# A change to a kernel

A Trainium2 kernel in raw Bass. Each change is traced through the code before it is run; then its result is given, and at the end why.

## The inputs

From the reference program:

~~~python
kernel_name = 'mk_adj_preln_d2_adj_512_130db9'
_drawn_inputs = setup_inputs
def setup_inputs(seed: int = 0):
    np.random.seed(seed)
    _w = jnp.asarray
    def _rec_inputs():
        import jax
        import jax.numpy as jnp
        _gk = jax.random.key(seed)
        x = 7.22e-05 + 1 * jax.random.normal(jax.random.fold_in(_gk, 1), (64, 256, 512), jnp.float32)
        _a = jax.random.bernoulli(jax.random.fold_in(_gk, 2), 0.125, (64, 256, 256))
        _a = jnp.logical_or(_a, jnp.swapaxes(_a, -1, -2))
        _a = jnp.logical_or(_a, jnp.eye(256, dtype=bool))
        _af = _a.astype(jnp.float32)
        _af = _af * jax.random.uniform(jax.random.fold_in(_gk, 3), (64, 256, 256), jnp.float32, 0.05, 1)
        adj = _af
        return x, adj
    x, adj = _rec_inputs()
    def _L0_gnn_setup():
        import jax, jax.numpy as jnp
        import numpy as np
        B, N, D = (8, 2048, 512)
        key = jax.random.key(seed)
        ks = jax.random.split(key, 8)
        scale = 0.5 / np.sqrt(D)
        x = jax.random.normal(ks[0], (B, N, D), dtype=jnp.float32)
        adj = jax.random.uniform(ks[1], (B, N, N), dtype=jnp.float32)
        Wq_w = jax.random.normal(ks[2], (D, D), dtype=jnp.float32) * scale
        Wk_w = jax.random.normal(ks[3], (D, D), dtype=jnp.float32) * scale
        Wv_w = jax.random.normal(ks[4], (D, D), dtype=jnp.float32) * scale
        Wq_b = jnp.zeros((D,), dtype=jnp.float32)
        Wk_b = jnp.zeros((D,), dtype=jnp.float32)
        Wv_b = jnp.zeros((D,), dtype=jnp.float32)
        return {'x': x, 'adj': adj, 'Wq_w': Wq_w, 'Wq_b': Wq_b, 'Wk_w': Wk_w, 'Wk_b': Wk_b, 'Wv_w': Wv_w, 'Wv_b': Wv_b}
    _L0_gnn_all = _L0_gnn_setup()
    _L0_gnn_in = {k: v for k, v in _L0_gnn_all.items() if k in ('Wq_w', 'Wq_b', 'Wk_w', 'Wk_b', 'Wv_w', 'Wv_b', )}
    del _L0_gnn_all
    def _L1_gnn_setup():
        import jax, jax.numpy as jnp
        import numpy as np
        EPS = 1e-06
        key = jax.random.key(seed)
        k1, k2, k3 = jax.random.split(key, 3)
        B, N, F, O = (8, 4096, 512, 512)
        x = jax.random.normal(k1, (B, N, F), dtype=jnp.float32)
        adj = jax.random.uniform(k2, (B, N, N), dtype=jnp.float32)
        W = jax.random.normal(k3, (O, 2 * F), dtype=jnp.float32) * (1.0 / np.sqrt(2 * F))
        return {'x': x, 'adj': adj, 'W': W}
    _L1_gnn_all = _L1_gnn_setup()
    _L1_gnn_in = {k: v for k, v in _L1_gnn_all.items() if k in ('W', )}
    del _L1_gnn_all
    return {
        "x": x,
        "adj": adj,
        "L0_gnn_Wq_w": _L0_gnn_in["Wq_w"],
        "L0_gnn_Wq_b": _L0_gnn_in["Wq_b"],
        "L0_gnn_Wk_w": _L0_gnn_in["Wk_w"],
        "L0_gnn_Wk_b": _L0_gnn_in["Wk_b"],
        "L0_gnn_Wv_w": _L0_gnn_in["Wv_w"],
        "L0_gnn_Wv_b": _L0_gnn_in["Wv_b"],
        "L1_gnn_W": _L1_gnn_in["W"],
    }
def setup_inputs(seed=0):
    import zlib
    import numpy as np
    out = dict(_drawn_inputs(seed))
    spreads = {'L0_gnn_Wq_b': (0.0, 0.1), 'L0_gnn_Wk_b': (0.0, 0.1), 'L0_gnn_Wv_b': (0.0, 0.1)}
    factors = {}
    for name, (base, spread) in spreads.items():
        noise = np.random.default_rng([zlib.crc32(name.encode()), seed]).standard_normal(out[name].shape)
        drawn = base * np.exp(spread * noise) if base else spread * noise
        out[name] = jnp.asarray(drawn.astype(out[name].dtype))
    for name, factor in factors.items():
        out[name] = (out[name] * factor).astype(out[name].dtype)
    return out
~~~

## The kernel

This version passes the check below.

~~~python
from contextlib import ExitStack
import concourse.bass as bass
from concourse import mybir
F32 = mybir.dt.float32
F32R = mybir.dt.float32r
I32 = mybir.dt.int32
ALU = mybir.AluOpType
ACT = mybir.ActivationFunctionType
AX_X = mybir.AxisListType.X
P = 128
LN_EPS = 1e-5
DEG_EPS = 1e-6
L0_BANK, L1_BANK, TR_BANK = 0, 4, 6
def gnn_layers(nc, x, x_t, adj, adj_t, wq, bq, wk, bk, wv_t, bv, w1_t, out):
    graphs, nodes, dim = x.shape
    G = 2
    PAIRS = graphs // G
    NT = nodes // P
    T = G * NT
    DT = dim // P
    N = T * P
    assert graphs % G == 0 and PAIRS >= 4 and NT == 2 and T == 4 and DT == 4 and dim == 512
    x_d = x.rearrange("(i g) (t p) d -> i p (g t) d", g=G, p=P)
    adj_d = adj.rearrange("(i g) (t p) j -> i p (g t) j", g=G, p=P)
    adjT_d = adj_t.rearrange("(i g) (t p) n -> i p (g t) n", g=G, p=P)
    xT_d = x_t.rearrange("(i g) (c p) n -> i g p c n", g=G, p=P)
    out_d = out.rearrange("(i g) (t p) d -> i (g t) p d", g=G, p=P)
    norms_d = nc.dram_tensor("norms", (P, 2 * T), F32, kind="Internal").ap()
    with ExitStack() as ctx:
        def sb(name, shape, dt=F32):
            return ctx.enter_context(nc.sbuf_tensor(name, shape, dt))
        def sem(name):
            return ctx.enter_context(nc.semaphore(name))
        n_h, n_l = sb("n_h", [P, DT, dim], F32R), sb("n_l", [P, DT, dim], F32R)
        wv_h, wv_l = sb("wv_h", [P, DT, dim], F32R), sb("wv_l", [P, DT, dim], F32R)
        wa_h, wa_l = sb("wa_h", [P, DT, dim], F32R), sb("wa_l", [P, DT, dim], F32R)
        wb_h, wb_l = sb("wb_h", [P, DT, dim], F32R), sb("wb_l", [P, DT, dim], F32R)
        hT_h, hT_l = sb("hT_h", [P, DT, N], F32R), sb("hT_l", [P, DT, N], F32R)
        gT_h, gT_l = sb("gT_h", [P, DT, N], F32R), sb("gT_l", [P, DT, N], F32R)
        kz_h, kz_l = sb("kz_h", [P, 4, 512], F32R), sb("kz_l", [P, 4, 512], F32R)
        v_h, v_l = sb("v_h", [P, T, dim], F32R), sb("v_l", [P, T, dim], F32R)
        w_h, w_l = sb("w_h", [P, G, NT, nodes], F32R), sb("w_l", [P, G, NT, nodes], F32R)
        at_h, at_l = sb("at_h", [P, T, nodes], F32R), sb("at_l", [P, T, nodes], F32R)
        x_in = sb("x_in", [P, T, dim])
        xb = sb("xb", [P, T, dim])
        x1 = sb("x1", [P, T, dim])
        h = sb("h", [P, T, dim])
        xT = sb("xT", [P, DT, N])
        y = sb("y", [P, dim])
        shared = sb("shared", [P, T * nodes])
        adj_in = shared[:, :].rearrange("p (t j) -> p t j", t=T)
        norms = shared[:, :].rearrange("q (p k) -> q k p", k=2 * T)
        adjT = sb("adjT", [P, T, nodes])
        sum_h, sum_l = sb("sum_h", [P, G, nodes], F32R), sb("sum_l", [P, G, nodes], F32R)
        w = sb("w", [P, G, NT, nodes])
        wb_parts = w[:, :, :, :].rearrange("p g t n -> p g (t n)")
        shared_w = shared[:, :].rearrange("p (t o) -> p t o", o=dim)
        weight_pieces = [((wv_h, wv_l), slice(0, DT), wv_t, xT[:, :, :]),
                         ((wa_h, wa_l), slice(0, 2), w1_t[0:dim], shared_w),
                         ((wa_h, wa_l), slice(2, DT), w1_t[0:dim], wb_parts),
                         ((wb_h, wb_l), slice(0, DT), w1_t[dim:2 * dim], x1[:, :, :])]
        PIECES = len(weight_pieces)
        ident = sb("ident", [P, P])
        diagonal = sb("diagonal", [P, P], I32)
        ones = sb("ones", [P, 2], F32R)
        minus_half = sb("minus_half", [P, NT])
        bv_b = sb("bv_b", [P, dim])
        u_b = sb("u_b", [P, dim])
        bq_c, bk_c = sb("bq_c", [P, DT]), sb("bk_c", [P, DT])
        kp_bias = sb("kp_bias", [P, DT])
        bqk = sb("bqk", [P, 1])
        key_bias = sb("key_bias", [P, T])
        stats = [sb(f"stats{n}", [P, T, 6]) for n in range(2)]
        mean_var = [sb(f"mean_var{n}", [P, T, 2]) for n in range(2)]
        var_eps = [sb(f"var_eps{n}", [P, T]) for n in range(2)]
        mean_sum = [sb(f"mean_sum{n}", [P, T]) for n in range(2)]
        rs = [sb(f"rs{n}", [P, 2, T]) for n in range(2)]
        half_rstd = [sb(f"half_rstd{n}", [P, T]) for n in range(2)]
        deg, deg_inv = sb("deg", [P, T]), sb("deg_inv", [P, T])
        sums, sum_inv = sb("sums", [P, T]), sb("sum_inv", [P, T])
        bank = [ctx.enter_context(nc.psum_tensor(f"bank{b}", [P, 512], F32)) for b in range(8)]
        wqk_loaded = [sem(f"wqk_loaded{o}") for o in range(DT)]
        bias_loaded, bv_loaded = sem("bias_loaded"), sem("bv_loaded")
        weight_loaded = [sem(f"weight_loaded{n}") for n in range(PIECES)]
        consts, ident_zero, ident_done = sem("consts"), sem("ident_zero"), sem("ident_done")
        diagonal_done = sem("diagonal_done")
        parts_done, setup_psum = sem("parts_done"), sem("setup_psum")
        n_high, n_split = sem("n_high"), sem("n_split")
        u_done, bias_columns_done = sem("u_done"), sem("bias_columns_done")
        weight_high, weight_split = sem("weight_high"), sem("weight_split")
        x_loaded, adj_loaded, adjT_loaded = sem("x_loaded"), sem("adj_loaded"), sem("adjT_loaded")
        xT_loaded, norms_stored, norms_loaded = sem("xT_loaded"), sem("norms_stored"), sem("norms_loaded")
        out_stored = [sem(f"out_stored{t}") for t in range(T)]
        xT_scaled, xT_shifted = sem("xT_scaled"), sem("xT_shifted")
        stats_done = [sem(f"stats_done{n}") for n in range(2)]
        aggr_done = [sem(f"aggr_done{n}") for n in range(2)]
        moments_done = [sem(f"moments_done{n}") for n in range(2)]
        rstd_done = [sem(f"rstd_done{n}") for n in range(2)]
        shift_done = [sem(f"shift_done{n}") for n in range(2)]
        h_done = [sem(f"h_done{n}") for n in range(2)]
        key_bias_done, xb_done = sem("key_bias_done"), sem("xb_done")
        deg_done = sem("deg_done")
        hT_psum, hT_high, hT_split = sem("hT_psum"), sem("hT_high"), sem("hT_split")
        gT_psum, gT_high, gT_split = sem("gT_psum"), sem("gT_high"), sem("gT_split")
        at_high, at_split = sem("at_high"), sem("at_split")
        kp_psum, kp_high, kp_split = sem("kp_psum"), sem("kp_high"), sem("kp_split")
        v_psum, v_high, v_split = sem("v_psum"), sem("v_high"), sem("v_split")
        z_psum, z_high, z_split = sem("z_psum"), sem("z_high"), sem("z_split")
        score_psum, exp_done = sem("score_psum"), sem("exp_done")
        w_done, w_high, w_split, w_summed = sem("w_done"), sem("w_high"), sem("w_split"), sem("w_summed")
        sum_taken = sem("sum_taken")
        sum_high, sum_split = sem("sum_high"), sem("sum_split")
        sum_psum, sum_inv_done = sem("sum_psum"), sem("sum_inv_done")
        av_psum, x1_done = sem("av_psum"), sem("x1_done")
        ha_psum, ha_copied = sem("ha_psum"), sem("ha_copied")
        az_psum, y_done, x2_done = sem("az_psum"), sem("y_done"), sem("x2_done")
        def steps(engine, step):
            step(0, layer1=False)
            step(1)
            with engine.Fori(2, PAIRS - 1) as i:
                step(i)
            step(PAIRS - 1, more=False)
            step(PAIRS, layer0=False, more=False)
        def split_w(engine, i, g):
            engine.wait_ge(w_high, G * i + g + 1)
            engine.tensor_tensor(w_l[:, g], w[:, g], w_h[:, g].bitcast(F32), ALU.subtract).then_inc(w_split, 1)
            engine.wait_ge(w_split, G * i + g + 1)
            engine.tensor_tensor(w[:, g, 0, :], w[:, g, 0, :], w[:, g, 1, :], ALU.add).then_inc(w_summed, 1)
        block = ctx.enter_context(nc.Block())
        @block.sync
        def _(sp):
            def load_x(i):
                sp.dma_start(x_in[:, :, :], x_d[i]).then_inc(x_loaded, 16)
            def load_adjT(i):
                sp.dma_start(adjT[:, :, :], adjT_d[i]).then_inc(adjT_loaded, 16)
            def load_xT(i):
                for g in range(G):
                    sp.dma_start(xT[:, :, g * nodes:(g + 1) * nodes], xT_d[i, g]).then_inc(xT_loaded, 16)
            for o in range(DT):
                rows = slice(o * P, (o + 1) * P)
                sp.dma_start(x1[:, o, :], wq[rows]).then_inc(wqk_loaded[o], 16)
                sp.dma_start(xb[:, o, :], wk[rows]).then_inc(wqk_loaded[o], 16)
            sp.dma_start(bq_c[:, :], bq.rearrange("(t p) -> p t", p=P),
                         allow_slow_non_contiguous=True).then_inc(bias_loaded, 16)
            sp.dma_start(bk_c[:, :], bk.rearrange("(t p) -> p t", p=P),
                         allow_slow_non_contiguous=True).then_inc(bias_loaded, 16)
            load_x(0)
            sp.dma_start(bv_b[:, :], bv.rearrange("(a d) -> a d", a=1).to_broadcast([P, dim])).then_inc(bv_loaded, 16)
            load_adjT(0)
            def load_weight(n):
                _, tiles, src, place = weight_pieces[n]
                sp.dma_start(place, src.rearrange("(t p) o -> p t o", p=P)[:, tiles, :]).then_inc(weight_loaded[n], 16)
            load_weight(0)
            load_weight(1)
            sp.wait_ge(xb_done, T)
            load_x(1)
            sp.wait_ge(weight_split, 2)
            load_xT(1)
            sp.wait_ge(setup_psum, DT + 2)
            load_weight(2)
            def step(i, layer0=True, layer1=True, more=True):
                if layer1:
                    j = i - 1
                    sp.wait_ge(xT_shifted, DT * (i if layer0 else i - 1))
                    sp.dma_start(adj_in, adj_d[j]).then_inc(adj_loaded, 16)
                if layer1 and more:
                    sp.wait_ge(xb_done, T * (i + 1))
                    load_x(i + 1)
                    sp.wait_ge(hT_split, DT * (i + 1))
                    load_xT(i + 1)
                if more:
                    sp.wait_ge(shift_done[0], G * (i + 2))
                    sp.dma_start(norms_d, rs[0][:, :, :].rearrange("p k t -> p (k t)")).then_inc(norms_stored, 16)
                    sp.wait_ge(norms_stored, 16 * (i + 1))
                    sp.dma_start(shared[:, :], norms_d.rearrange("(a p) k -> a (p k)", a=1).to_broadcast([P, P * 2 * T])
                                 ).then_inc(norms_loaded, 16)
                if not layer1:
                    load_weight(3)
                if layer1:
                    for t in range(T):
                        sp.wait_ge(x2_done, T * j + t + 1)
                        sp.dma_start(out_d[j, t], (x1 if layer0 else x_in)[:, t, :]).then_inc(out_stored[t], 16)
                if more:
                    sp.wait_ge(at_split, i + 1)
                    load_adjT(i + 1)
            steps(sp, step)
            for t in range(T):
                sp.wait_ge(out_stored[t], 16 * PAIRS)
        @block.gpsimd
        def _(pool):
            pool.memset(minus_half[:, :], -0.5).then_inc(consts, 1)
            pool.memset(y[:, :], 1.0).then_inc(consts, 1)
            pool.memset(ident[:, :], 0.0).then_inc(ident_zero, 1)
            pool.wait_ge(ident_zero, 1)
            pool.affine_select(out=ident[:, :], in_=ident[:, :], compare_op=ALU.not_equal, fill=1.0,
                               base=0, pattern=[[-1, P]], channel_multiplier=1).then_inc(ident_done, 1)
            pool.wait_ge(ident_done, 1)
            pool.tensor_scalar(diagonal[:, :], ident[:, :], -1.0, None, ALU.mult).then_inc(diagonal_done, 1)
            def scale_and_shift(n, i):
                for g in range(G):
                    tiles = slice(NT * g, NT * g + NT)
                    pool.wait_ge(moments_done[n], 2 * (G * i + g + 1))
                    pool.tensor_tensor(rs[n][:, 0, tiles], var_eps[n][:, tiles], minus_half[:, :],
                                       ALU.pow).then_inc(rstd_done[n], 1)
                    pool.wait_ge(rstd_done[n], 2 * (G * i + g) + 1)
                    pool.tensor_tensor(half_rstd[n][:, tiles], rs[n][:, 0, tiles], minus_half[:, :],
                                       ALU.mult).then_inc(rstd_done[n], 1)
                    pool.wait_ge(rstd_done[n], 2 * (G * i + g) + 2)
                    pool.tensor_tensor(rs[n][:, 1, tiles], mean_sum[n][:, tiles], half_rstd[n][:, tiles],
                                       ALU.mult).then_inc(shift_done[n], 1)
            def add_bv(i):
                pool.wait_ge(x_loaded, 16 * (i + 1))
                for t in range(T):
                    pool.tensor_tensor(xb[:, t, :], x_in[:, t, :], bv_b[:, :], ALU.add).then_inc(xb_done, 1)
            def xT_step(i, k):
                if k == 0:
                    pool.wait_ge(xT_loaded, 16 * G * i)
                    pool.wait_ge(norms_loaded, 16 * i)
                for c in range(DT):
                    if k:
                        pool.wait_ge(xT_scaled, DT * (i - 1) + c + 1)
                    tile = xT[:, c, :].rearrange("p (t n) -> p t n", t=T)
                    pool.tensor_tensor(tile, tile, norms[:, k * T:(k + 1) * T, :],
                                       (ALU.mult, ALU.add)[k]).then_inc((xT_scaled, xT_shifted)[k], 1)
            pool.wait_ge(consts, 2)
            pool.tensor_copy(ones[:, :], y[:, 0:2]).then_inc(consts, 1)
            scale_and_shift(0, 0)
            pool.wait_ge(bv_loaded, 16)
            pool.wait_ge(setup_psum, DT + 1)
            def step(i, layer0=True, layer1=True, more=True):
                if not layer0:
                    return
                if layer1:
                    scale_and_shift(1, i - 1)
                    pool.wait_ge(x1_done, T * i)
                add_bv(i)
                if not layer1:
                    scale_and_shift(0, i + 1)
                    xT_step(i + 1, 0)
                if layer1:
                    for g in range(G):
                        split_w(pool, i, g)
                if layer1 and more:
                    scale_and_shift(0, i + 1)
                    xT_step(i + 1, 0)
                pool.wait_ge(sum_high, i + 1)
                pool.tensor_tensor(sum_l[:, :, :], w[:, :, 0, :], sum_h[:, :, :].bitcast(F32),
                                   ALU.subtract).then_inc(sum_split, 1)
                if more:
                    xT_step(i + 1, 1)
                else:
                    scale_and_shift(1, i)
                pool.wait_ge(at_high, i + 1)
                pool.tensor_tensor(at_l[:, :, :], adjT[:, :, :], at_h[:, :, :].bitcast(F32),
                                   ALU.subtract).then_inc(at_split, 1)
            steps(pool, step)
        @block.tensor
        def _(pe):
            def product(dst, terms, start=True, stop=True):
                for n, (lh, ll, rh, rl) in enumerate(terms):
                    first, last = start and n == 0, stop and n == len(terms) - 1
                    pe.matmul(dst, lh, rh, start=first, stop=False)
                    pe.matmul(dst, lh, rl, start=False, stop=False)
                    mm = pe.matmul(dst, ll, rh, start=False, stop=last)
                return mm
            def turn_h(dst, tile):
                for t in range(T):
                    mm = pe.transpose(dst[:, t * P:(t + 1) * P], h[:, t, tile * P:(tile + 1) * P], ident[:, :])
                return mm
            def turn_first(dt):
                if dt == 0:
                    pe.wait_ge(h_done[0], T)
                if dt >= 2:
                    pe.wait_ge(hT_split, dt - 1)
                turn_h(bank[TR_BANK + dt % 2], dt).then_inc(hT_psum, 1)
            for o in range(DT):
                pe.wait_ge(wqk_loaded[o], 32)
                for t in range(DT):
                    mm = pe.matmul(bank[t][:, :], xb[:, o, t * P:(t + 1) * P], x1[:, o, :],
                                   start=(o == 0), stop=(o == DT - 1))
                    if o == DT - 1:
                        mm.then_inc(setup_psum, 1)
            pe.wait_ge(ident_done, 1)
            turn_first(0)
            turn_first(1)
            pe.wait_ge(consts, 2)
            pe.wait_ge(parts_done, 2 * DT + 1)
            ones_f = y[:, 0:P]
            pe.matmul(bank[5][:, :], ones_f, wb_parts[:, 0, :], start=True, stop=True).then_inc(setup_psum, 1)
            turn_first(2)
            turn_first(3)
            for t in range(DT):
                pe.matmul(bank[4][:, t:t + 1], wb_parts[:, 1, t * P:(t + 1) * P], ones_f[:, 0:1], start=True, stop=True)
            pe.matmul(bank[4][:, DT:DT + 1], ones_f, sums[:, 0:1], start=True, stop=True).then_inc(setup_psum, 1)
            pe.wait_ge(n_split, DT)
            def step(i, layer0=True, layer1=True, more=True):
                j = i - 1
                first = isinstance(i, int) and i == 1
                g_h, g_l = (gT_h, gT_l) if layer0 else (hT_h, hT_l)
                def kp(dt):
                    pe.wait_ge(hT_split, DT * (i + 1))
                    if layer1:
                        pe.wait_ge(x1_done, T * j + dt + 1)
                    cols = slice(dt * P, (dt + 1) * P)
                    product(bank[L0_BANK + (dt + 2) % 4][:, :],
                            [(n_h[:, c, cols], n_l[:, c, cols], hT_h[:, c, :], hT_l[:, c, :]) for c in range(DT)]
                            ).then_inc(kp_psum, 1)
                def turn_g(j, dt):
                    if dt == 0:
                        pe.wait_ge(h_done[1], T * (j + 1))
                        pe.wait_ge(sum_inv_done, j + 1)
                    if dt >= 2:
                        pe.wait_ge(gT_split, DT * j + dt - 1)
                    turn_h(bank[TR_BANK + dt % 2], dt).then_inc(gT_psum, 1)
                def scores(g):
                    queries = slice(g * nodes, (g + 1) * nodes)
                    for kt in range(NT):
                        keys = slice(g * nodes + kt * P, g * nodes + (kt + 1) * P)
                        dst = bank[L0_BANK + g][:, kt * nodes:(kt + 1) * nodes]
                        terms = [(kz_h[:, c, keys], kz_l[:, c, keys], hT_h[:, c, queries], hT_l[:, c, queries])
                                 for c in range(DT)]
                        if g == 0 and kt == 0:
                            pe.wait_ge(kp_split, DT * i + DT - 1)
                            product(dst, terms[:-1], stop=False)
                            pe.wait_ge(kp_split, DT * (i + 1))
                            product(dst, terms[-1:], start=False)
                        else:
                            mm = product(dst, terms)
                    mm.then_inc(score_psum, 1)
                def project(dst, src_h, src_l, t, m_h, m_l):
                    rows = slice(t * P, (t + 1) * P)
                    return product(dst, [(src_h[:, c, rows], src_l[:, c, rows], m_h[:, c, :], m_l[:, c, :])
                                         for c in range(DT)])
                def z(t):
                    if t == 0:
                        pe.wait_ge(gT_split, DT * (j + 1))
                        if first:
                            pe.wait_ge(weight_split, PIECES)
                    if t >= 2:
                        pe.wait_ge(z_split, T * j + t - 1)
                    elif not first:
                        pe.wait_ge((ha_copied, y_done)[t], T * j)
                    project(bank[L1_BANK + t % 2][:, :], g_h, g_l, t, wb_h, wb_l).then_inc(z_psum, 1)
                def v(t):
                    if t == 0 and not layer1:
                        pe.wait_ge(weight_split, 1)
                    if t >= 2:
                        pe.wait_ge(exp_done, NT * (G * i + t - 1))
                    project(bank[L0_BANK + (t + 2) % 4][:, :], hT_h, hT_l, t, wv_h, wv_l).then_inc(v_psum, 1)
                def layer1_products(t):
                    g, it = divmod(t, NT)
                    if t == 0:
                        pe.wait_ge(z_split, T * j + 3)
                    else:
                        pe.wait_ge(ha_copied, T * j + t)
                    project(bank[L1_BANK][:, :], g_h, g_l, t, wa_h, wa_l).then_inc(ha_psum, 1)
                    if t == 0:
                        pe.wait_ge(z_split, T * (j + 1))
                        pe.wait_ge(at_split, j + 1)
                    else:
                        pe.wait_ge(y_done, T * j + t)
                    rows = slice(it * P, (it + 1) * P)
                    tiles = range(NT * g, NT * (g + 1))
                    product(bank[L1_BANK + 1][:, :],
                            [(at_h[:, c, rows], at_l[:, c, rows], kz_h[:, c, :], kz_l[:, c, :]) for c in tiles]
                            ).then_inc(az_psum, 1)
                def sums():
                    pe.wait_ge(sum_split, i + 1)
                    if not layer1:
                        pe.wait_ge(consts, 3)
                    pe.wait_ge(*((gT_split, DT * i) if layer1 else (hT_split, DT)))
                    every, all_ones = bank[TR_BANK][:, :], ones[:, 0:1].to_broadcast([P, P])
                    pe.matmul(every, all_ones, sum_h[:, :, :].rearrange("p g n -> p (g n)"), start=True, stop=False)
                    mm = pe.matmul(every, all_ones, sum_l[:, :, :].rearrange("p g n -> p (g n)"), start=False, stop=True)
                    mm.then_inc(sum_psum, 1)
                def av(t):
                    g, qt = divmod(t, NT)
                    if qt == 0:
                        pe.wait_ge(v_split, T * i + NT * (g + 1))
                        pe.wait_ge(w_split, G * i + g + 1)
                    cols = slice(qt * P, (qt + 1) * P)
                    product(bank[L0_BANK + (t + 2) % 4][:, :],
                            [(w_h[:, g, c, cols], w_l[:, g, c, cols], v_h[:, NT * g + c, :], v_l[:, NT * g + c, :])
                             for c in range(NT)]).then_inc(av_psum, 1)
                if layer0:
                    kp(0)
                    kp(1)
                    kp(2)
                    kp(3)
                    if layer1:
                        turn_g(j, 0)
                        turn_g(j, 1)
                    scores(0)
                    if layer1:
                        turn_g(j, 2)
                        turn_g(j, 3)
                    scores(1)
                if layer1:
                    for t in range(T):
                        z(t)
                if layer0:
                    for t in range(T):
                        v(t)
                if layer1 and more:
                    for t in range(T):
                        layer1_products(t)
                if layer0:
                    if layer1:
                        sums()
                    for t in range(T):
                        av(t)
                        if not layer1 and t == 1:
                            sums()
                if not more:
                    layer1_products(0)
                    layer1_products(1)
                    if layer0:
                        turn_g(i, 0)
                        turn_g(i, 1)
                    layer1_products(2)
                    if layer0:
                        turn_g(i, 2)
                        turn_g(i, 3)
                    layer1_products(3)
            steps(pe, step)
        @block.scalar
        def _(act):
            def high(dst, src, full, count, done):
                act.wait_ge(full, count)
                nc.scalar.activation(dst, src, ACT.Copy).then_inc(done, 1)
            def relu_norm(n, src, i, t):
                if t % NT == 0:
                    act.wait_ge(shift_done[n], G * i + t // NT + 1)
                nc.scalar.activation(h[:, t, :], src[:, t, :], ACT.Relu, bias=rs[n][:, 1, t:t + 1],
                                     scale=rs[n][:, 0, t:t + 1]).then_inc(h_done[n], 1)
            def high_hT(i, dt):
                if dt == 0:
                    act.wait_ge(v_psum, T * i)
                act.wait_ge(xT_shifted, DT * (i - 1) + dt + 1)
                nc.scalar.activation(hT_h[:, dt, :], xT[:, dt, :], ACT.Relu).then_inc(hT_high, 1)
            for t in range(T):
                relu_norm(0, x_in, 0, t)
            for t in range(DT):
                high(n_h[:, t, :], bank[t][:, :], setup_psum, t + 1, n_high)
            for dt in range(DT):
                high(hT_h[:, dt, :], bank[TR_BANK + dt % 2][:, :], hT_psum, dt + 1, hT_high)
            def high_weight(n):
                (hi, _), tiles, _, place = weight_pieces[n]
                act.wait_ge(weight_loaded[n], 16)
                nc.scalar.activation(hi[:, tiles, :], place, ACT.Copy).then_inc(weight_high, 1)
            high_weight(0)
            high_weight(1)
            def step(i, layer0=True, layer1=True, more=True):
                j = i - 1
                first = isinstance(i, int) and i == 1
                def high_kp(dt):
                    if dt == 0 and not layer1:
                        act.wait_ge(bias_columns_done, 2)
                    act.wait_ge(kp_psum, DT * i + dt + 1)
                    nc.scalar.activation(kz_h[:, dt, :], bank[L0_BANK + (dt + 2) % 4][:, :], ACT.Identity,
                                         bias=kp_bias[:, dt:dt + 1]).then_inc(kp_high, 1)
                def high_gT(j, dt, dst=gT_h):
                    high(dst[:, dt, :], bank[TR_BANK + dt % 2][:, :], gT_psum, DT * j + dt + 1, gT_high)
                def copy_ha(t):
                    act.wait_ge(ha_psum, T * j + t + 1)
                    if not (first and t == 0):
                        act.wait_ge(x2_done, T * j + t)
                    nc.scalar.activation(y[:, :], bank[L1_BANK][:, :], ACT.Copy).then_inc(ha_copied, 1)
                def exp(g):
                    if g == 0:
                        act.wait_ge(key_bias_done, T * (i + 1))
                    act.wait_ge(score_psum, G * i + g + 1)
                    for kt in range(NT):
                        nc.scalar.activation(w[:, g, kt, :], bank[L0_BANK + g][:, kt * nodes:(kt + 1) * nodes], ACT.Exp,
                                             bias=key_bias[:, NT * g + kt:NT * g + kt + 1]).then_inc(exp_done, 1)
                def high_z(t):
                    high(kz_h[:, t, :], bank[L1_BANK + t % 2][:, :], z_psum, T * j + t + 1, z_high)
                def high_v(t):
                    high(v_h[:, t, :], bank[L0_BANK + (t + 2) % 4][:, :], v_psum, T * i + t + 1, v_high)
                def high_w(g):
                    act.wait_ge(w_done, G * i + g + 1)
                    nc.scalar.activation(w_h[:, g], w[:, g], ACT.Copy).then_inc(w_high, 1)
                if layer0:
                    if layer1:
                        act.wait_ge(key_bias_done, T * (i + 1))
                        relu_norm(1, x1, j, 0)
                        relu_norm(1, x1, j, 1)
                    high_kp(0)
                    high_kp(1)
                    if layer1:
                        relu_norm(1, x1, j, 2)
                        relu_norm(1, x1, j, 3)
                    high_kp(2)
                    high_kp(3)
                    if layer1:
                        high_gT(j, 0)
                        high_gT(j, 1)
                    else:
                        high_weight(2)
                        act.wait_ge(weight_split, 3)
                    exp(0)
                    if layer1:
                        high_gT(j, 2)
                        high_gT(j, 3)
                    exp(1)
                    high_w(0)
                    high_w(1)
                if layer1:
                    high_z(0)
                    high_z(1)
                else:
                    high_v(0)
                if more:
                    relu_norm(0, x_in, i + 1, 0)
                    relu_norm(0, x_in, i + 1, 1)
                if layer1:
                    high_z(2)
                else:
                    high_v(1)
                if layer0:
                    act.wait_ge(w_summed, G * (i + 1))
                    nc.scalar.activation(sum_h[:, :, :], w[:, :, 0, :], ACT.Copy).then_inc(sum_high, 1)
                if more:
                    relu_norm(0, x_in, i + 1, 2)
                    relu_norm(0, x_in, i + 1, 3)
                if not layer1:
                    high_weight(3)
                if layer1:
                    high_z(3)
                if layer0:
                    if layer1:
                        high_v(0)
                        high_v(1)
                    high_v(2)
                    high_v(3)
                if more:
                    for t in range(T):
                        if layer1:
                            copy_ha(t)
                        high_hT(i + 1, t)
                elif layer0:
                    copy_ha(0)
                    for t in range(T):
                        relu_norm(1, x_in, i, t)
                    copy_ha(1)
                    high_gT(i, 0, hT_h)
                    high_gT(i, 1, hT_h)
                    copy_ha(2)
                    high_gT(i, 2, hT_h)
                    high_gT(i, 3, hT_h)
                    copy_ha(3)
                else:
                    for t in range(T):
                        copy_ha(t)
                if layer0:
                    act.wait_ge(adjT_loaded, 16 * (i + 1))
                    if layer1:
                        act.wait_ge(az_psum, T * (j + 1))
                    nc.scalar.activation(at_h[:, :, :], adjT[:, :, :], ACT.Copy).then_inc(at_high, 1)
            steps(act, step)
        @block.vector
        def _(dve):
            def low(dst, src, high_part, high_done, count, done):
                dve.wait_ge(high_done, count)
                nc.vector.tensor_tensor(dst, src, high_part.bitcast(F32), ALU.subtract).then_inc(done, 1)
            def low_hT(i, dt):
                dve.wait_ge(hT_high, DT * i + dt + 1)
                nc.vector.scalar_tensor_tensor(out=hT_l[:, dt, :], in0=xT[:, dt, :], scalar=0.0,
                                               in1=hT_h[:, dt, :].bitcast(F32), op0=ALU.max,
                                               op1=ALU.subtract).then_inc(hT_split, 1)
            def tile_stats(n, src, t):
                nc.vector.bn_stats(stats[n][:, t, :], src[:, t, :]).then_inc(stats_done[n], 1)
            def moments(n, i, g):
                tiles = slice(NT * g, NT * g + NT)
                dve.wait_ge(stats_done[n], T * i + NT * (g + 1))
                nc.vector.tensor_tensor(mean_sum[n][:, tiles], stats[n][:, tiles, 1], stats[n][:, tiles, 4],
                                        ALU.add).then_inc(moments_done[n], 1)
                for t in range(NT * g, NT * g + NT):
                    nc.vector.bn_aggr(mean_var[n][:, t, :], stats[n][:, t, :]).then_inc(aggr_done[n], 1)
                dve.wait_ge(aggr_done[n], T * i + NT * (g + 1))
                nc.vector.tensor_scalar(var_eps[n][:, tiles], mean_var[n][:, tiles, 1], LN_EPS, None,
                                        ALU.add).then_inc(moments_done[n], 1)
            def layer0_stats(i, g):
                dve.wait_ge(x_loaded, 16 * (i + 1))
                for t in range(NT * g, NT * (g + 1)):
                    tile_stats(0, x_in, t)
                moments(0, i, g)
            def degrees(i):
                dve.wait_ge(adj_loaded, 16 * (i + 1))
                nc.vector.tensor_reduce(deg[:, :], adj_in, AX_X, ALU.add).then_inc(deg_done, 1)
                dve.wait_ge(deg_done, 3 * i + 1)
                nc.vector.tensor_scalar(deg[:, :], deg[:, :], DEG_EPS, None, ALU.max).then_inc(deg_done, 1)
                dve.wait_ge(deg_done, 3 * i + 2)
                nc.vector.reciprocal(deg_inv[:, :], deg[:, :]).then_inc(deg_done, 1)
            def key_biases(i, g, ahead=True):
                dve.wait_ge(h_done[0], T * i + NT * (g + 1))
                if ahead and g == 0:
                    dve.wait_ge(exp_done, T * i)
                for t in range(NT * g, NT * (g + 1)):
                    nc.vector.tensor_tensor_reduce(h[:, t, :], h[:, t, :], u_b[:, :], 1.0, bqk[:, 0:1],
                                                   ALU.mult, ALU.add, key_bias[:, t:t + 1]).then_inc(key_bias_done, 1)
            for g in range(G):
                layer0_stats(0, g)
            dve.wait_ge(bias_loaded, 32)
            for o in range(DT):
                dve.wait_ge(wqk_loaded[o], 32)
                for k, (rows, bias) in enumerate(((xb, bq_c), (x1, bk_c))):
                    if o == 0:
                        nc.vector.tensor_scalar(wb_parts[:, k, :], rows[:, o, :], bias[:, o:o + 1], None,
                                                ALU.mult).then_inc(parts_done, 1)
                    else:
                        dve.wait_ge(parts_done, 2 * o - 1 + k)
                        nc.vector.scalar_tensor_tensor(out=wb_parts[:, k, :], in0=rows[:, o, :], scalar=bias[:, o:o + 1],
                                                       in1=wb_parts[:, k, :], op0=ALU.mult,
                                                       op1=ALU.add).then_inc(parts_done, 1)
            nc.vector.tensor_tensor_reduce(sum_inv[:, :], bq_c[:, :], bk_c[:, :], 1.0, 0.0, ALU.mult, ALU.add,
                                           sums[:, 0:1]).then_inc(parts_done, 1)
            for t in range(DT):
                low(n_l[:, t, :], bank[t][:, :], n_h[:, t, :], n_high, t + 1, n_split)
            for dt in range(DT):
                low(hT_l[:, dt, :], bank[TR_BANK + dt % 2][:, :], hT_h[:, dt, :], hT_high, dt + 1, hT_split)
            dve.wait_ge(setup_psum, DT + 1)
            dve.wait_ge(diagonal_done, 1)
            nc.vector.tensor_copy(u_b[:, :], bank[5][:, :]).then_inc(u_done, 1)
            def low_weight(n):
                (hi, lo), tiles, _, place = weight_pieces[n]
                low(lo[:, tiles, :], place, hi[:, tiles, :], weight_high, n + 1, weight_split)
            low_weight(0)
            low_weight(1)
            dve.wait_ge(setup_psum, DT + 2)
            nc.vector.tensor_copy(kp_bias[:, :], bank[4][:, 0:DT]).then_inc(bias_columns_done, 1)
            nc.vector.tensor_copy(bqk[:, :], bank[4][:, DT:DT + 1]).then_inc(bias_columns_done, 1)
            dve.wait_ge(bias_columns_done, 2)
            dve.wait_ge(u_done, 1)
            def step(i, layer0=True, layer1=True, more=True):
                j = i - 1
                first = isinstance(i, int) and i == 1
                def low_kp(dt):
                    dve.wait_ge(kp_high, DT * i + dt + 1)
                    nc.vector.scalar_tensor_tensor(out=kz_l[:, dt, :], in0=bank[L0_BANK + (dt + 2) % 4][:, :],
                                                   scalar=kp_bias[:, dt:dt + 1], in1=kz_h[:, dt, :].bitcast(F32),
                                                   op0=ALU.add, op1=ALU.subtract).then_inc(kp_split, 1)
                def low_gT(j, dt, hi=gT_h, lo=gT_l):
                    low(lo[:, dt, :], bank[TR_BANK + dt % 2][:, :], hi[:, dt, :], gT_high, DT * j + dt + 1, gT_split)
                def weigh(g):
                    if g == 0:
                        dve.wait_ge(adjT_loaded, 16 * (i + 1))
                    dve.wait_ge(exp_done, T * i + NT * (g + 1))
                    nc.vector.tensor_tensor(w[:, g], w[:, g], adjT[:, NT * g:NT * (g + 1), :], ALU.mult).then_inc(w_done, 1)
                def low_z(t):
                    low(kz_l[:, t, :], bank[L1_BANK + t % 2][:, :], kz_h[:, t, :], z_high, T * j + t + 1, z_split)
                def low_v(t):
                    low(v_l[:, t, :], bank[L0_BANK + (t + 2) % 4][:, :], v_h[:, t, :], v_high, T * i + t + 1, v_split)
                def layer1_result(t):
                    dve.wait_ge(az_psum, T * j + t + 1)
                    dve.wait_ge(ha_copied, T * j + t + 1)
                    nc.vector.scalar_tensor_tensor(out=y[:, :], in0=bank[L1_BANK + 1][:, :],
                                                   scalar=deg_inv[:, t:t + 1], in1=y[:, :],
                                                   op0=ALU.mult, op1=ALU.add).then_inc(y_done, 1)
                    dve.wait_ge(y_done, T * j + t + 1)
                    place = (x1 if layer0 else x_in)[:, t, :]
                    nc.vector.scalar_tensor_tensor(out=place, in0=y[:, :], scalar=0.0, in1=place,
                                                   op0=ALU.max, op1=ALU.add).then_inc(x2_done, 1)
                def layer0_result(t):
                    dst = x1 if more else x_in
                    dve.wait_ge(xb_done, T * i + t + 1)
                    dve.wait_ge(av_psum, T * i + t + 1)
                    if layer1 and more:
                        dve.wait_ge(out_stored[t], 16 * (j + 1))
                    nc.vector.scalar_tensor_tensor(out=dst[:, t, :], in0=bank[L0_BANK + (t + 2) % 4][:, :],
                                                   scalar=sum_inv[:, t:t + 1], in1=xb[:, t, :],
                                                   op0=ALU.mult, op1=ALU.add).then_inc(x1_done, 1)
                def layer1_stats(t):
                    dve.wait_ge(x1_done, T * i + t + 1)
                    tile_stats(1, x1 if more else x_in, t)
                def sum_inverses():
                    dve.wait_ge(key_bias_done, T * (i + 2) if more else T * (i + 1))
                    dve.wait_ge(sum_psum, i + 1)
                    own = h[:, 0, :].rearrange("p (t n) -> p t n", t=T)
                    every = bank[TR_BANK][:, :].rearrange("p (t n) -> p t n", t=T)
                    mask = diagonal[:, :].rearrange("p (a n) -> p a n", a=1).to_broadcast([P, T, P])
                    nc.vector.tensor_tensor(own.bitcast(I32), every.bitcast(I32), mask,
                                            ALU.bitwise_and).then_inc(sum_taken, 1)
                    dve.wait_ge(sum_taken, 2 * i + 1)
                    nc.vector.tensor_reduce(sums[:, :], own, AX_X, ALU.add).then_inc(sum_taken, 1)
                    dve.wait_ge(sum_taken, 2 * i + 2)
                    nc.vector.reciprocal(sum_inv[:, :], sums[:, :]).then_inc(sum_inv_done, 1)
                    dve.wait_ge(sum_inv_done, i + 1)
                if layer0:
                    low_kp(0)
                    low_kp(1)
                    if layer1:
                        degrees(j)
                    else:
                        layer0_stats(1, 0)
                    low_kp(2)
                    if not layer1:
                        layer0_stats(1, 1)
                    low_kp(3)
                    if layer1:
                        low_gT(j, 0)
                        low_gT(j, 1)
                    else:
                        low_weight(2)
                        key_biases(0, 0, ahead=False)
                        key_biases(0, 1)
                    weigh(0)
                    if layer1:
                        low_gT(j, 2)
                        low_gT(j, 3)
                    weigh(1)
                    if not layer1:
                        for g in range(G):
                            split_w(dve, 0, g)
                if layer1 and more:
                    layer0_stats(i + 1, 0)
                if layer1:
                    low_z(0)
                if layer1 and more:
                    layer0_stats(i + 1, 1)
                if layer1:
                    low_z(1)
                    low_z(2)
                    low_z(3)
                    if not layer0:
                        degrees(j)
                if layer0:
                    low_v(0)
                    low_v(1)
                if more:
                    key_biases(i + 1, 0)
                    key_biases(i + 1, 1)
                if not layer1:
                    low_weight(3)
                if layer0:
                    low_v(2)
                    low_v(3)
                if layer1:
                    dve.wait_ge(deg_done, 3 * (j + 1))
                if more and layer1:
                    for t in range(T):
                        layer1_result(t)
                        low_hT(i + 1, t)
                if layer0:
                    if not layer1:
                        for t in range(T - 1):
                            low_hT(1, t)
                    sum_inverses()
                    if not layer1:
                        low_hT(1, T - 1)
                    layer0_result(0)
                    layer1_stats(0)
                    layer0_result(1)
                    layer0_result(2)
                    layer1_stats(1)
                    moments(1, i, 0)
                    layer0_result(3)
                    layer1_stats(2)
                    layer1_stats(3)
                    moments(1, i, 1)
                if not more:
                    layer1_result(0)
                    layer1_result(1)
                    if layer0:
                        low_gT(i, 0, hT_h, hT_l)
                        low_gT(i, 1, hT_h, hT_l)
                    layer1_result(2)
                    if layer0:
                        low_gT(i, 2, hT_h, hT_l)
                        low_gT(i, 3, hT_h, hT_l)
                    layer1_result(3)
            steps(dve, step)
_OUT = (64, 256, 512)
def kernel(**inputs):
    import numpy as _np
    import concourse.bacc as _bacc
    from concourse.bass_utils import run_bass_kernel_spmd as _run
    arrays = {
        "x": inputs["x"], "x_t": _np.swapaxes(inputs["x"], 1, 2), "adj": inputs["adj"], "adj_t": _np.swapaxes(inputs["adj"], 1, 2),
        "wq": inputs["L0_gnn_Wq_w"], "bq": inputs["L0_gnn_Wq_b"],
        "wk": inputs["L0_gnn_Wk_w"], "bk": inputs["L0_gnn_Wk_b"],
        "wv_t": _np.transpose(inputs["L0_gnn_Wv_w"]), "bv": inputs["L0_gnn_Wv_b"],
        "w1_t": _np.transpose(inputs["L1_gnn_W"]),
    }
    arrays = {name: _np.ascontiguousarray(a) for name, a in arrays.items()}
    nc = _bacc.Bacc("TRN2", target_bir_lowering=False, num_devices=1)
    args = [nc.dram_tensor(name, a.shape, F32, kind="ExternalInput").ap() for name, a in arrays.items()]
    out = nc.dram_tensor("out", _OUT, F32, kind="ExternalOutput").ap()
    gnn_layers(nc, *args, out)
    r = _run(nc, [arrays], core_ids=[0])
    return r.results[0]["out"]
~~~

## The check

Each version is built for the chip and then run in the instruction-level simulator with its race detector on. The run must end, and the outputs must be finite and agree with the reference within bounds. A version can fail by a data race, a semaphore race, a deadlock, NaN or inf, wrong values, a read of memory that it has not written, or a refusal by the build. The simulator fills memory that was never written with NaN and refuses most reads of bytes that still belong to an earlier tile. The race detector takes semaphore waits and drains, with what follows from them, as order. Queue order serves between TensorE's matmuls and transposes, except in the row-tile case below; on another engine it does not order a compute instruction's write after an earlier compute instruction's read, whatever the distance. It also counts as data races, when nothing orders them, two engines on one PSUM bank and 32-partition quadrant, reads included; two matmuls from different row tiles of one tiling mode into one bank and quadrant; and two Pool instructions in which different Q7 cores both read or both write the same 16 partitions, the cores being counted from each operand's start partition. A wait on an engine's compute instruction covers its earlier compute instructions. Most reads of SBUF or PSUM bytes last written under another tensor's name are refused, padding included.

## Change 1, to the kernel above

~~~diff
--- before.py
+++ after.py
@@ -11,6 +11,7 @@
 LN_EPS = 1e-5
 DEG_EPS = 1e-6
 L0_BANK, L1_BANK, TR_BANK = 0, 4, 6
+KP_BANK = (7, 4, 5, 2)
 def gnn_layers(nc, x, x_t, adj, adj_t, wq, bq, wk, bk, wv_t, bv, w1_t, out):
     graphs, nodes, dim = x.shape
     G = 2
@@ -298,11 +299,22 @@
                 first = isinstance(i, int) and i == 1
                 g_h, g_l = (gT_h, gT_l) if layer0 else (hT_h, hT_l)
                 def kp(dt):
-                    pe.wait_ge(hT_split, DT * (i + 1))
-                    if layer1:
-                        pe.wait_ge(x1_done, T * j + dt + 1)
+                    if dt == 0:
+                        pe.wait_ge(hT_split, DT * (i + 1))
+                    elif dt == 1:
+                        if not layer1:
+                            pe.wait_ge(bias_columns_done, 2)
+                        elif not first:
+                            pe.wait_ge(ha_copied, T * j)
+                    elif dt == 2:
+                        if not layer1:
+                            pe.wait_ge(u_done, 1)
+                        elif not first:
+                            pe.wait_ge(y_done, T * j)
+                    elif layer1:
+                        pe.wait_ge(x1_done, T * j + 1)
                     cols = slice(dt * P, (dt + 1) * P)
-                    product(bank[L0_BANK + (dt + 2) % 4][:, :],
+                    product(bank[KP_BANK[dt]][:, :],
                             [(n_h[:, c, cols], n_l[:, c, cols], hT_h[:, c, :], hT_l[:, c, :]) for c in range(DT)]
                             ).then_inc(kp_psum, 1)
                 def turn_g(j, dt):
@@ -320,6 +332,8 @@
                         terms = [(kz_h[:, c, keys], kz_l[:, c, keys], hT_h[:, c, queries], hT_l[:, c, queries])
                                  for c in range(DT)]
                         if g == 0 and kt == 0:
+                            if layer1:
+                                pe.wait_ge(x1_done, T * (j + 1))
                             pe.wait_ge(kp_split, DT * i + DT - 1)
                             product(dst, terms[:-1], stop=False)
                             pe.wait_ge(kp_split, DT * (i + 1))
@@ -457,7 +471,7 @@
                     if dt == 0 and not layer1:
                         act.wait_ge(bias_columns_done, 2)
                     act.wait_ge(kp_psum, DT * i + dt + 1)
-                    nc.scalar.activation(kz_h[:, dt, :], bank[L0_BANK + (dt + 2) % 4][:, :], ACT.Identity,
+                    nc.scalar.activation(kz_h[:, dt, :], bank[KP_BANK[dt]][:, :], ACT.Identity,
                                          bias=kp_bias[:, dt:dt + 1]).then_inc(kp_high, 1)
                 def high_gT(j, dt, dst=gT_h):
                     high(dst[:, dt, :], bank[TR_BANK + dt % 2][:, :], gT_psum, DT * j + dt + 1, gT_high)
@@ -637,7 +651,7 @@
                 first = isinstance(i, int) and i == 1
                 def low_kp(dt):
                     dve.wait_ge(kp_high, DT * i + dt + 1)
-                    nc.vector.scalar_tensor_tensor(out=kz_l[:, dt, :], in0=bank[L0_BANK + (dt + 2) % 4][:, :],
+                    nc.vector.scalar_tensor_tensor(out=kz_l[:, dt, :], in0=bank[KP_BANK[dt]][:, :],
                                                    scalar=kp_bias[:, dt:dt + 1], in1=kz_h[:, dt, :].bitcast(F32),
                                                    op0=ALU.add, op1=ALU.subtract).then_inc(kp_split, 1)
                 def low_gT(j, dt, hi=gT_h, lo=gT_l):
~~~

### Trace

1. The hunks in order.
   - Hunk 1 adds `KP_BANK = (7, 4, 5, 2)`.
   - Hunk 2 changes PE `kp(dt)`. The old target banks 2,3,0,1 become 7,4,5,2, and the waits are replaced per `dt`: `hT_split`, then `bias_columns_done`/`ha_copied`, then `u_done`/`y_done`, then `x1_done` at T*j+1.
   - Hunk 3 adds `x1_done >= T*(j+1)` on PE before the first product of `scores(0)`.
   - Hunk 4 makes ACT `high_kp` read `bank[KP_BANK[dt]]`.
   - Hunk 5 makes DVE `low_kp` read the same bank as its `in0`.

2. Legality and shape. Each target is still a whole [128,512] F32 bank, so a product fills exactly 2 KiB. ACT reads one PSUM tensor. `low_kp` has one PSUM tensor input, and its `in1` is `kz_h` in SBUF. The three uses share one tuple, so writer and readers agree on the bank. No allocation grows.

3. Step 0, bank by bank: what was there before each kp?
   - Bank 7 held `turn_first(1)` and `turn_first(3)`. `kp(0)` waits for `hT_split >= 4`, which is reached by the last prologue `low(hT_l...)`, itself behind `hT_high`. Both readers are covered.
   - Bank 4 held the bias columns. DVE reads them in two `tensor_copy` calls that raise `bias_columns_done` to 2, and `kp(1)` waits for 2.
   - Bank 5 held u. `u_done >= 1` precedes `kp(2)`.
   - Bank 2 held setup product 2, read by ACT and DVE. `pe.wait_ge(n_split, DT)` before the steps covers it.

4. Can the new step-0 waits hang? `bias_columns_done` needs `setup_psum` at DT+2=6, raised by PE before `kp(0)`. It also comes after `low_weight(0)` and `low_weight(1)`, which need `high_weight(0)` and `high_weight(1)` in ACT's prologue. Those need only loads 0 and 1, which SP issues without waiting on kp. No cycle forms.

5. Step 1 (j=0, `first` true), entry to each kp. `kp(0)` waits for `hT_split >= 8`. Banks 7, 4 and 5 were last used by kp(0..2) of step 0, and `scores(0)` of step 0 waited for `kp_split >= 4`, so the missing `ha_copied` and `y_done` waits cost nothing here. Bank 2 was last written by `av(0)`. DVE `layer0_result(0)` reads it and brings `x1_done` to 1, and `kp(3)` waits for T*0+1=1.

6. Middle trip, i=5, j=4, entry.
   - Bank 4 last held `layer1_products(3)` of step 4. Its reader is the ACT `copy_ha(3)` with j'=3, giving `ha_copied`=16. `kp(1)` waits for T*j=16.
   - Bank 5 last held az, read by `layer1_result`, giving `y_done`=16. `kp(2)` waits for 16.
   - Bank 7 last held `turn_g(3,3)`. In step 4, `z(0)` waited for `gT_split >= 16`, covering both readers.
   - Bank 2 is behind `x1_done >= 17`, the first result of step 4.

   Every kp write finds its bank free, also at i=63 (j=62, `ha_copied >= 248`).

7. Banks 3, 0 and 1 lost their per-dt `x1_done` waits. Who writes them next? `scores(0)` writes bank 0 and `scores(1)` bank 1, after the new `x1_done >= T*(j+1)`, which covers all four results of the previous step. Bank 3 is written by `v(1)`, later still. The added wait is met by DVE work of the previous step, and it creates no cycle.

8. kz reuse: the early kp lets `high_kp(0)` overwrite `kz_h[:,0]`, read by az products of the previous step. Those matmuls precede `kp(0)` on PE, and the Trainium skill's TensorE page says matmuls complete in program order, so `kp_psum` covers them.

9. Exit side: who overwrites the kp banks before their readers finish? Bank 4 goes to `z(0)`, bank 5 to `z(1)` and bank 2 to `v(0)`. All follow `scores(0)`, where PE waited for `kp_split >= DT*(i+1)`. These three close.

10. Bank 7 is different. With `layer1`, PE runs `kp(0..3)`, `turn_g(j,0)`, `turn_g(j,1)`, and only then `scores(0)`. `turn_g(j,1)` transposes into `bank[TR_BANK + 1]` = bank 7, all 512 columns and all partitions. Its own code has no wait: `dt == 0` waits belong to `turn_g(j,0)`, and the `gT_split` wait is for `dt >= 2`. Inherited are `h_done[1] >= T*(j+1)` and `sum_inv_done >= j+1`.

11. Is ACT's read of bank 7 covered? ACT order in step 1 is relu_norm 0,1, `high_kp(0)`, `high_kp(1)`, relu_norm 2,3. `h_done[1]`=4 comes from relu_norm 3, after `high_kp(0)`. Yes, it is covered.

12. Is DVE's read covered? `low_kp(0)` waits for `kp_high >= DT*i+1` = 5 and reads bank 7, raising `kp_split` to 5. Each PE wait up to `turn_g(1)` in step 1:
   - `hT_split >= 8`, `x1_done >= 1` and `sum_inv_done >= 1` are DVE increments of step 0, before `low_kp(0)`.
   - `h_done[1] >= 4` comes from ACT. Before it ACT waited on `key_bias_done >= 8` (step 0), `shift_done[1]` at 1 and 2, and `kp_psum`.
   - `shift_done[1]` comes from Pool `scale_and_shift(1, 0)`, which waits on `moments_done[1]` up to 4, also DVE work of step 0.

   No path contains `kp_split >= 5` or any DVE instruction after `low_kp(0)`. At i=5, `ha_copied >= 16` and `y_done >= 16` are likewise from the previous step. The first `kp_split` wait is in `scores(0)`, after the transpose.

13. So PE's transpose into bank 7 and DVE's read of bank 7 are unordered in every step with both layers. If DVE lags, `kz_l[:,0]` takes transposed h; the detector counts the pair whatever the timing. `turn_g(j,3)` also uses bank 7, but it follows the `kp_split` waits.

14. Forecast: no legality, space or hang fault appears, and the entry waits hold. The first fault met is in step 1, `turn_g(0,1)` against `low_kp(0)` on bank 7, with no wait between them. A data race on PSUM is expected.

Verdict before the run: it fails with a data race (chance of passing: 3 in 100).

### Result

The version failed with a data race.

~~~text
PsumBankConflict: PSUM bank conflict (core 0): PE WRITE(bank7) and the earlier DVE READ(bank7) both use PSUM bank 7, partitions 0-31, and nothing orders them: the earlier instruction is DVE instruction #103 and engine PE is only synchronized with DVE instructions through #102.
Prior Instruction I-2518 : DVE TensorScalarPtr wait:S[kp_high]>=5 out=[dt.float32r@kz_l_set:[[2048, 128], [1, 512]]] in=[dt.float32@bank7_set:[[512, 128], [1, 512]], dt.float32@kp_bias_set:[[4, 128], [1, 1]], dt.float32@kz_h_set:[[2048, 128], [1, 512]]] op0=AluOpType.add reverse0=False op1=AluOpType.subtract reverse1=False apply_transpose=False is_tensor_scalar_addr=False is_scalar_tensor_tensor=True is_tensor_tensor_scan=False negate_second_output=False  update:S[kp_split]++1
Current Instruction I-789 :  PE Matmult out=[dt.float32@bank7_set:[[512, 128], [1, 128]]] in=[dt.float32@ident_set:[[128, 128], [1, 128]], dt.float32@h_set+128:[[2048, 128], [1, 128]]] start_tensor_calc=True stop_tensor_calc=True is_transpose=True tile_size=(128, 128) tile_position=(0, 0) 
~~~

## Trying a fix

Steps 10 to 13 found this fault. DVE #103, I-2518, is `low_kp(0)`: it waits `kp_high>=5` and reads bank7. PE I-789 is the first transpose of `turn_g(0, 1)`; PE knows DVE only through #102. A repair can put `kp_split >= DT * i + 1` before that transpose.

~~~diff
--- before.py
+++ after.py
@@ -404,4 +404,5 @@
                     if layer1:
                         turn_g(j, 0)
+                        pe.wait_ge(kp_split, DT * i + 1)
                         turn_g(j, 1)
                     scores(0)
~~~

The count `DT * i + 1` is reached by `low_kp(0)` of the same step, which itself follows `high_kp(0)`, so both readers of bank 7 are done before the transposes. DVE and ACT reach those reads needing only `kp(0)` and work before `turn_g(j, 1)`, so no cycle forms. Later increments come from the same engine in order. `turn_g(j, 3)` and the last-step turns already follow the waits in `scores(0)`. The remaining risk is a second conflict hidden behind this one; the other banks trace clean. Chance of passing: 93 in 100.

The patched version passed the check.

The run confirms that the added wait closes the conflict on bank 7 and that no second fault or deadlock follows; the patched version was not run on a chip. The patch cures the fault. It gives up the overlap of `turn_g(j, 1)` with `low_kp(0)`, while the new banks and entry waits of the change stay. No other place needs the same wait, since `turn_g(j, 3)` already follows `scores(0)`.

## Why change 1 failed

The PSUM page of the Trainium skill gives the rule: two engines on one bank and quadrant need an order between them. Before the change the kp products used banks 2, 3, 0 and 1, so `turn_g` never met an unread kp result. On a chip, by that page, overlapping accesses raise an error and spoil reads, and an earlier transpose would replace the data; whether the timing meets there is not run.

The trace in hindsight. The decision fell in steps 10 to 12, which hold. Step 6 is false at "also at i=63 (j=62, `ha_copied >= 248`)": `PAIRS = graphs // G` is 64 / 2 = 32, so the last step with both layers is i=31, j=30, and the wait there is for 120. Its conclusion still holds at that value. The patched version, which adds only one wait, bears out in the simulator what the trace concluded on the entry waits, the other kp banks and the hang question.

To carry over. When a PSUM result is moved to a bank that another product also uses, check that waits, direct or inherited, put its write after every reader of what the bank held before, and the bank's next writer after every reader of the moved result; here the next writer was `turn_g(j, 1)`, and ACT's read was covered and DVE's was not.
